# A change to a kernel

A Trainium2 kernel in raw Bass. Each change is traced through the code before it is run; then its result is given, and at the end why.

## The inputs

From the reference program:

~~~python
kernel_name = 'mk_decoder_preln_d1_seqx_r4_3bfc90'
~~~

The reference program's inputs, by name, type and shape:

~~~text
x: float32 [8, 256, 256]
ctx_1024: float32 [8, 256, 256]
L0_attn_in_proj_w: float32 [1160, 256]
L0_attn_conv_w: float32 [640, 4]
L0_attn_conv_b: float32 [640]
L0_attn_dt_bias: float32 [8]
L0_attn_A_log: float32 [8]
L0_attn_D: float32 [8]
L0_attn_ssm_norm_w: float32 [512]
L0_attn_out_proj_w: float32 [256, 512]
L0_attn_rms_w: float32 [256]
L0_attn_fc1_w: float32 [2048, 256]
L0_attn_fc2_w: float32 [256, 1024]
L0_xattn_igate_w: float32 [4, 768]
L0_xattn_igate_b: float32 [4]
L0_xattn_fgate_w: float32 [4, 768]
L0_xattn_fgate_b: float32 [4]
L0_xattn_out_w: float32 [256]
L0_ffn_w_gate: float32 [704, 256]
L0_ffn_w_up: float32 [704, 256]
L0_ffn_w_down: float32 [256, 704]
~~~

## The kernel

This version passes the check below. Parts that the changes do not touch are left out, as marked.

~~~python
from contextlib import ExitStack
import concourse.bass as bass
from concourse import mybir
F32 = mybir.dt.float32
I32 = mybir.dt.int32
BF16 = mybir.dt.bfloat16
ALU = mybir.AluOpType
ACT = mybir.ActivationFunctionType
AX = mybir.AxisListType
P = 128
B, S, D = 8, 256, 256
C = S // P
T = B * C
KD = D // P
DI = 2 * D
NH, HD, NS = 8, 64, 64
CONV = 4
NCH = (DI + 2 * NS) // P
DIN = 2 * DI + 2 * NS + NH
HM = 4 * D
KM = HM // P
XH, XD = 4, 64
FF = 704
KF = -(-FF // P)
GU_ROWS = 2 * FF // P
FFN_W = GU_ROWS * D + KD * FF
QB = 16
LN_EPS = 1e-5
GRID = 1.5 * 2.0 ** 22
SHRINK = 1.0 - 2.0 ** -22
MASKED = -1e30
LEAD = 8
COUNTS = {
    "project": ("x_in0 x_in1 ln_stats ln_mv ln_ve ln_rstd u_ready u_saved u_read uT_ps uT_ready uT_used xbc_ps "
        "xpad_ready conv_step conv_ready silu_ready xsT_ps xs_saved z_ps z_saved dt_ps dt_saved g_ps g_saved"),
    "scan": ("ramp_ready seg_ps seg_read decay_ready m_ready dtx_ready edtx_ready g01_ready y_ps dx_ready "
        "off_ready y_sum y_sum2 yg_ready ms_ready ms_mean rs_ready ygT_ps ygT_ready o_ps u2_ready ms2_ready "
        "ms2_mean rs2_ready xn_ready xnT_ps xnT_ready xu_ready"),
    "mlp": ("wq_step x_u k_in0 k_in1 fc1_ps gate_ready hid_ready fc2_ps x1_ready q_stats q_mv_ready q_ve_ready q_rstd_ready "
        "q_ready qT_ps qT_ready qT_kept gates_ps gates_saved"),
    "mlstm": ("half_ps r_in0 r_in1 in0 in1 v_in0 v_in1 arg0_ps arg1_ps w0_exp w1_exp qk_ps w_ready num_ps post h_read c_ready sq_ready v_ready "
        "v_mean v_rstd hn_ready hn_scaled x2_ready"),
    "ffn": ("f_stats f_mv_ready f_ve_ready f_rstd_ready xf_norm xq_step xT_ps xT_ready gu_ps sg_ready h_prod "
        "hq_step h_lifted x_lifted hT_ps hT_ready dn_ps y_ready y_out0 y_out1"),
}
class Shared:
    pass
def row(buf, i):
    return buf[:, bass.ds(i, 1), :].rearrange("p o c -> p (o c)")
def inner(ap, n):
    return ap.unsqueeze(len(ap.shape)).to_broadcast([*ap.shape, n])
def middle(ap, n):
    return ap.unsqueeze(1).to_broadcast([ap.shape[0], n, ap.shape[1]])
def carry(eng, m):
    eng.sem_inc(m.carried, 1)
def depth_of(stages):
    return max(lag for _, lag in stages)
def step(units, stages, s):
    for stage, lag in stages:
        if 0 <= s - lag < units:
            stage(s - lag, (s - lag) % 2)
def steady(eng, units, stages, start, end):
    loops = (end - start) // 2
    if loops:
        with eng.Fori(0, loops) as j:
            for q in range(2):
                for stage, lag in stages:
                    stage(2 * j + (start + q - lag), (start + q - lag) % 2)
    for s in range(start + 2 * loops, end):
        step(units, stages, s)
def pipeline(eng, units, stages):
    depth = depth_of(stages)
    for s in range(depth):
        step(units, stages, s)
# ... lines 75 to 91 stand in the diff
    ctx = ExitStack()
    with ctx:
        scope = [ctx]
        def sb(name, shape, dt=F32):
            return scope[-1].enter_context(nc.sbuf_tensor(name, shape, dt))
        def plain(names):
            return {n: ctx.enter_context(nc.semaphore(n)) for n in names.split()}
        def counting(names):
            made = plain(names)
            m.to_raise += made.values()
            return made
        ps = ctx.enter_context(nc.psum_tensor("ps", [P, 8, 512], F32))
        bank = [ps[:, k, :] for k in range(8)]
        m = Shared()
        m.nc, m.a, m.out, m.sb, m.plain, m.bank, m.ps = nc, a, out, sb, plain, bank, ps
        m.to_raise = []
        m.counts = {phase: counting(names) for phase, names in COUNTS.items()}
        m.carried = plain("carried")["carried"]
        m.later_in = plain("later_in")["later_in"]
        m.x_res = sb("x_res", [P, T, D])
        m.u_res = sb("u_res", [P, T, D])
        m.xnT = sb("xnT", [P, B, KD * S])
        m.w_out = sb("w_out", [P, DI // P, D])
        m.w_fc1 = sb("w_fc1", [P, KD, 2 * HM])
        m.norm_w = sb("norm_w", [P, DI // P])
        m.rms_w = sb("rms_w", [P, KD])
        m.conv_w = sb("conv_w", [P, NCH, CONV])
        m.conv_b = sb("conv_b", [P, NCH])
        m.head_c = sb("head_c", [P, 3, NH])
        m.gate_w = sb("gate_w", [P, 6, 2 * XH])
        m.gate_kv = sb("gate_kv", [P, KD, 2 * XH])
        m.gate_b = sb("gate_b", [P, 2 * XH])
        m.out_w = sb("out_w", [P, D])
        m.ident = sb("ident", [P, P])
        m.le = sb("le", [P, P])
        m.gt = sb("gt", [P, P])
        m.causal = sb("causal", [P, 3, P])
        m.ident_h = sb("ident_h", [P, P], BF16)
        m.masked_h = sb("masked_h", [P, P], BF16)
        m.minus_half = sb("minus_half", [P, 16])
        m.grid_bias = sb("grid_bias", [P, 1])
        m.minus_one = sb("minus_one", [P, P], BF16)
        def phase(*fns):
            inner_scope = ExitStack()
            with inner_scope:
                scope.append(inner_scope)
                for fn in fns:
                    if isinstance(fn, tuple):
                        phase(*fn)
                    else:
                        fn(m)
                scope.pop()
        def allot_mamba(m):
            m.zs = sb("zs", [P, T, DI])
            m.xs = sb("xs", [P, T, DI])
            m.scores = sb("scores", [P, B, 3 * P])
            m.dt_raw = sb("dt_raw", [P, T, NH])
            m.dt = sb("dt", [P, T, NH])
            m.da = sb("da", [P, T, NH])
            m.decay_to_end = sb("decay_to_end", [P, T, NH])
            m.decay_from_start = sb("decay_from_start", [P, T, NH])
        def allot_mlstm(m):
            m.w_fc2 = sb("w_fc2", [P, KM, D])
            m.w_gu = sb("w_gu", [P, KD, 2 * FF])
            m.w_dn = sb("w_dn", [P, KF, D])
            m.graw = sb("graw", [P, T, 2 * XH])
            m.a_tok = sb("a_tok", [P, C * B * XH])
            m.nm_tok = sb("nm_tok", [P, C * B * XH])
        def allot_ffn_w(m):
            m.ffn_w = sb("ffn_w", [P, FFN_W])
        phase(allot_mamba, (project,), (time_steps,), (scan,))
        if stop == "scan":
            phase(dump_u)
            return
        if stop == "mlp":
            phase(allot_mlstm, (allot_ffn_w, (mlp,), (gates,)), (dump,))
            return
        if stop == "mlstm":
            phase(allot_mlstm, (allot_ffn_w, (mlp,), (gates,)), (mixer_and_ffn,))
            return
        phase(allot_mlstm, (allot_ffn_w, (mlp,), (gates,)), (mixer_and_ffn,))
def dump(m):
    nc = m.nc
    s = m.plain("dumped")
    with nc.Block() as block:
        @block.sync
        def _(sp):
            sp.dma_start(m.out.rearrange("t p d -> p t d"), m.x_res[:]).then_inc(s["dumped"], 16)
            sp.wait_ge(s["dumped"], 16)
def dump_u(m):
    nc = m.nc
    s = m.plain("dumped added")
    with nc.Block() as block:
# ... lines 185 to 188 left out
        def _(sp):
            sp.wait_ge(s["added"], 1)
            sp.dma_start(m.out.rearrange("t p d -> p t d"), m.x_res[:]).then_inc(s["dumped"], 16)
            sp.wait_ge(s["dumped"], 16)
# ... lines 193 to 217 left out
def project(m):
# ... lines 219 to 239 left out
    with nc.Block() as block:
        @block.sync
        def _(sp):
            src = m.a["x"].rearrange("(t p) d -> p t d", p=P)
            def load_x(b, p):
                sp.wait_ge(x_in[p], LEAD + 8 * b - 8 * p)
                here = bass.ds(C * b, C)
                sp.dma_start(m.x_res[:, here, :], src[:, here, :]).then_inc(x_in[p], 16)
            pipeline(sp, B, [(load_x, 0)])
            for dst, name in m.LATER:
                sp.dma_start(dst[:], m.a[name]).then_inc(m.later_in, 16)
        @block.vector
        def _(dve):
# ... lines 253 to 271 left out
            def convolve(tiles):
                def stage(b, p):
                    dve.wait_ge(t["taps_in"], 16 * len(TAPS))
                    dve.wait_ge(s["silu_ready"], LEAD + NCH * (b - 1))
                    for tap in range(CONV):
                        for k in tiles:
# ... lines 278 to 285 left out
                            ins = dve.scalar_tensor_tensor(conv[:, p, k, :], xpad[:, p, k, tap:tap + S],
# ... lines 287 to 300 left out
            pipeline(dve, B, [(dt_rows, 3), (convolve([0, 1]), 2), (apply, 1), (convolve([2, 3]), 2), (scores, 3),
                              (convolve([4]), 2), (stats, 0)])
        @block.gpsimd
        def _(pool):
# ... lines 305 to 311 left out
            pipeline(pool, B, [(rstds, 0)])
        @block.tensor
        def _(pe):
# ... lines 315 to 362 left out
            pipeline(pe, B, [(channels, 2), (score, 3), (rows, 2), (turn_x(0), 3), (turn_u, 1), (turn_x(1), 3)])
        @block.scalar
        def _(act):
# ... lines 366 to 415 left out
            pipeline(act, B, [*both, (gate(0), 2), (gate(1), 2), (save_x(0), 3), (turned, 1), (save_x(1), 3),
                              (keep, 1)])
def time_steps(m):
    nc, sb, bank = m.nc, m.sb, m.bank
    W = T * NH
    flat = lambda t: t[:].rearrange("p t h -> p (t h)")
    neg_a = sb("neg_a", [P, NH])
    work = [sb(f"sp{k}", [P, W]) for k in range(4)]
    s = m.plain("ts_dve ts_act ts_pe")
    with nc.Block() as block:
        @block.vector
        def _(dve):
# ... lines 428 to 431 left out
            dve.tensor_tensor(m.da[:], m.dt[:], middle(neg_a[:], T), ALU.mult).then_inc(s["ts_dve"], 1)
# ... lines 433 to 446 left out
def softplus_steps(dve, done, exp_done, out, x, work, sign, before=0):
    absx, e, s2, acc = (w[:] for w in work)
    n = 0
    def step(ins):
        nonlocal n
        n += 1
        ins.then_inc(done, 1)
        dve.wait_ge(done, before + n)
    step(dve.scalar_tensor_tensor(absx, x, -1.0, x, ALU.mult, ALU.max))
    dve.wait_ge(exp_done, 1)
    step(dve.tensor_scalar(s2, e, 2.0, None, ALU.add))
    step(dve.reciprocal(acc, s2))
    step(dve.tensor_tensor(e, e, acc, ALU.mult))
    step(dve.tensor_tensor(s2, e, e, ALU.mult))
    TERMS = 8
    step(dve.tensor_scalar(acc, s2, 1.0 / (2 * TERMS + 1), None, ALU.mult))
    for k in range(TERMS - 1, 0, -1):
        step(dve.scalar_tensor_tensor(acc, acc, 1.0 / (2 * k + 1), s2, ALU.add, ALU.mult))
    step(dve.scalar_tensor_tensor(acc, acc, 1.0, e, ALU.add, ALU.mult))
    step(dve.tensor_scalar(absx, x, sign, 0.0, ALU.mult, ALU.max))
    step(dve.scalar_tensor_tensor(out, acc, 2.0, absx, ALU.mult, ALU.add))
    if sign < 0:
        step(dve.tensor_scalar(out, out, -1.0, None, ALU.mult))
    return n
def scan(m):
# ... lines 472 to 489 left out
    with nc.Block() as block:
        @block.gpsimd
        def _(pool):
# ... lines 493 to 520 left out
            pipeline(pool, B, [(ramps, 0), (skips, 1), (norm_gate, 2), (norm_sum, 4)])
        @block.tensor
        def _(pe):
# ... lines 524 to 570 left out
            pipeline(pe, B, [
# ... lines 572 to 575 left out
        def _(act):
# ... lines 577 to 616 left out
            pipeline(act, B, [
# ... lines 618 to 621 left out
        def _(dve):
# ... lines 623 to 666 left out
            pipeline(dve, B, [
# ... lines 668 to 672 left out
class Quantiser:
# ... lines 674 to 684 left out
    def step(self, k, unit, x):
        dve, done = self.dve, self.done
        away = self.lifted is not None
        blocks = lambda t: t.rearrange("p (n q) -> p n q", q=QB)
        v, g, amax, scale, inv = self.v[:], self.g[:], self.amax[:], self.scale[:], self.inv[:]
        base = LEAD + (self.STEPS_AWAY if away else self.STEPS) * unit
        if away and k == 5:
            return
        if k > 0 and not (away and k == 6):
            dve.wait_ge(done, base + (k if k <= 5 or not away else k - 1))
        if k == 0:
            dve.tensor_reduce(amax, blocks(x), AX.X, ALU.max, apply_absolute_value=True).then_inc(done, 1)
        elif k == 1:
            dve.tensor_scalar(scale, amax, 1.0 / 6.0, 1e-12, ALU.mult, ALU.max).then_inc(done, 1)
        elif k == 2:
            dve.reciprocal(inv, scale).then_inc(done, 1)
        elif k == 3:
            dve.scalar_tensor_tensor(blocks(v), inner(inv, QB), SHRINK, blocks(x), ALU.mult, ALU.mult).then_inc(done, 1)
        elif k == 4:
            dve.tensor_scalar(g.bitcast(I32), v.bitcast(I32), 0x7F800000, None, ALU.bitwise_and).then_inc(done, 1)
        elif k == 5:
            dve.tensor_scalar(g, g, 1.0, GRID, ALU.max, ALU.mult).then_inc(done, 1)
        elif k == 6:
            if away:
                dve.wait_ge(self.lifted, LEAD + unit + 1)
            dve.scalar_tensor_tensor(v, g, self.lift, v, ALU.add, ALU.add).then_inc(done, 1)
        elif k == 7:
            dve.scalar_tensor_tensor(v, g, self.lift, v, ALU.add, ALU.subtract).then_inc(done, 1)
        else:
            dve.scalar_tensor_tensor(blocks(x), blocks(v), -1.0, inner(scale, QB), ALU.mult, ALU.mult).then_inc(done, 1)
def mlp(m):
# ... lines 716 to 728 left out
    UNIT = FFN_W // B
    wq = Quantiser(nc.vector, s["wq_step"], "wq", sb, UNIT)
    k_in = (s["k_in0"], s["k_in1"])
    with nc.Block() as block:
        @block.sync
        def _(sp):
            sp.dma_start(m.w_fc2[:], m.a["w_fc2"]).then_inc(t["fc2_in"], 16)
            def load_k(b, p):
                sp.wait_ge(s["gates_ps"], LEAD + b - 1)
                sp.dma_start(kT[:, p, :, :], m.a["ctxT"][:, :, bass.ds(b * S, S)]).then_inc(k_in[p], 16)
            pipeline(sp, B, [(load_k, 0)])
        @block.tensor
        def _(pe):
# ... lines 742 to 780 left out
            pipeline(pe, B, [
# ... lines 782 to 784 left out
        def _(act):
# ... lines 786 to 796 left out
            pipeline(act, B, [
# ... lines 798 to 800 left out
        def _(pool):
# ... lines 802 to 811 left out
            pipeline(pool, B, [(add_mamba, 0), (rstds, 1)])
        @block.vector
        def _(dve):
# ... lines 815 to 850 left out
            def weights(first, end):
                def stage(b, p):
# ... lines 853 to 855 left out
                    for k in range(first, end):
                        wq.step(k, b, m.ffn_w[:, bass.ds(b * UNIT, UNIT)])
# ... lines 858 to 860 left out
            pipeline(dve, B, [
                (pair(0), 0), (weights(0, 3), 1), (pair(1), 0), (weights(3, 5), 1), (pair(2), 0), (weights(5, 7), 1),
                (pair(3), 0), (weights(7, 9), 1), (residual, 1), (gate_rows, 2), (norm, 1)])
def gates(m):
    nc, sb, bank = m.nc, m.sb, m.bank
    ROWS = B * XH
# ... lines 867 to 889 left out
    with nc.Block() as block:
# ... lines 891 to 894 left out
        def _(dve):
# ... lines 896 to 902 left out
            def step(ins):
                nonlocal n
                n += 1
                ins.then_inc(s["gt_dve"], 1)
                dve.wait_ge(s["gt_dve"], n)
            dve.wait_ge(s["gt_pe"], 1)
            dve.tensor_copy(igT[:], bank[0][0:ROWS, 0:S])
            step(dve.tensor_copy(lfT[:], bank[1][0:ROWS, 0:S]))
            dve.wait_ge(s["gt_ones"], 1)
            step(dve.tensor_tensor_scan(cs[:], ones[:], lfT[:], 0.0, ALU.mult, ALU.add))
            step(dve.scalar_tensor_tensor(aT[:], cs[:], -1.0, lfT[:], ALU.mult, ALU.add))
            step(dve.tensor_tensor(aT[:], aT[:], igT[:], ALU.add))
            step(dve.tensor_tensor_scan(R[:], aT[:], aT[:], -3e38, ALU.max, ALU.max))
            step(dve.tensor_tensor(nm[:], cs[:], R[:], ALU.add))
            m.nm_at = n
            step(dve.tensor_copy(parts[:, 0, :], R[:]))
            step(dve.tensor_tensor(rest[:, 0, :], R[:], parts[:, 0, :], ALU.subtract))
            step(dve.tensor_copy(parts[:, 1, :], rest[:, 0, :]))
            step(dve.tensor_tensor(rest[:, 1, :], rest[:, 0, :], parts[:, 1, :], ALU.subtract))
            step(dve.tensor_copy(parts[:, 2, :], rest[:, 1, :]))
            m.parts_at = n
            dve.tensor_scalar(m.out_w[:], m.out_w[:], 1.0, None, ALU.add)
            dve.wait_ge(s["gt_pe"], 2)
            dve.tensor_copy(m.a_tok[:], bank[2][:, 0:C * ROWS])
            dve.tensor_scalar(m.nm_tok[:], bank[3][:, 0:C * ROWS], 1e-8, None, ALU.add)
        @block.scalar
        def _(act):
            act.wait_ge(s["gt_dve"], 2)
            act.activation(work[1][:], work[0][:], ACT.Exp, scale=-1.0).then_inc(s["gt_act"], 1)
            def save(n):
                dst = groups[n][1]
                act.wait_ge(s["w_turned"], n + 1)
                act.activation(dst, bank[4 + n % 4][0:dst.shape[0], 0:dst.shape[1]], ACT.Copy).then_inc(s["w_saved"], 1)
            for n in range(BETWEEN):
                save(n)
            act.wait_ge(s["gt_dve"], m.nm_at)
            act.activation(nm[:], nm[:], ACT.Exp, scale=-1.0).then_inc(s["gt_act"], 1)
            for n in range(BETWEEN, len(groups)):
                save(n)
        @block.sync
        def _(sp):
            sp.wait_ge(s["gt_dve"], m.parts_at)
            sp.dma_start(m.rows_dram, parts[:]).then_inc(s["gt_row"], 16)
            sp.wait_ge(s["gt_row"], 16)
        @block.tensor
        def _(pe):
            pe.wait_ge(s["gt_dve"], m.lf_at)
            for c in range(C):
                pe.transpose(bank[0][0:ROWS, c * P:(c + 1) * P], ig[:, c, :], m.ident[:])
                last = pe.transpose(bank[1][0:ROWS, c * P:(c + 1) * P], lf[:, c * ROWS:(c + 1) * ROWS], m.ident[:])
            last.then_inc(s["gt_pe"], 1)
            def turn(n):
                if n >= 4:
                    pe.wait_ge(s["w_saved"], n - 3)
                for k, src in enumerate(groups[n][0]):
                    last = pe.transpose(bank[4 + n % 4][0:src.shape[1], k * P:(k + 1) * P], src, m.ident[:])
                last.then_inc(s["w_turned"], 1)
            for n in range(BETWEEN):
                turn(n)
            pe.wait_ge(s["gt_act"], 2)
            for c in range(C):
                pe.transpose(bank[2][:, c * ROWS:(c + 1) * ROWS], aT[:, c * P:(c + 1) * P], m.ident[0:ROWS, 0:ROWS])
                last = pe.transpose(bank[3][:, c * ROWS:(c + 1) * ROWS], nm[:, c * P:(c + 1) * P],
                                    m.ident[0:ROWS, 0:ROWS])
            last.then_inc(s["gt_pe"], 1)
            for n in range(BETWEEN, len(groups)):
                turn(n)
def mixer_and_ffn(m):
    nc, sb, bank, ps = m.nc, m.sb, m.bank, m.ps
    rmax = sb("rmax", [P, 2, XH * S], BF16)
    v = sb("v", [P, 2, C, XH * (XD + 1)])
    kT = sb("kT2", [P, 2, KD, S])
    qT = sb("qT2", [P, 2, KD, S])
    w0 = sb("w0", [P, 2, XH, S])
    w1 = sb("w1", [P, 2, XH, P])
    den = sb("den", [P, 2, C * XH])
    h = sb("h", [P, 2, C * XH, XD])
    sq = sb("sq", [P, C * XH, XD])
    mu = sb("h_mean", [P, C * XH])
    var = sb("var", [P, 2, C * XH])
    rv = sb("rv", [P, 2, C * XH])
# ... lines 984 to 990 stand in the diff
        return ap.rearrange("p (c h) -> p c h", c=C)
    HALF = FF // 2
    st = sb("f_st", [P, 2, 6])
    mv = sb("f_mv", [P, 2, 2])
    ve = sb("f_ve", [P, 2, 1])
    rstd = sb("f_rstd", [P, 2, 1])
    xf = sb("xf", [P, 2, D])
    xT = sb("xT", [P, 2, KD * P])
    sg = sb("sg", [P, FF])
    hf = sb("hf", [P, 2, FF])
    hT = sb("hT", [P, 2, KF, P])
    y = sb("y", [P, 2, D])
    f = m.counts["ffn"]
    y_out = (f["y_out0"], f["y_out1"])
    xq = Quantiser(nc.vector, f["xq_step"], "xq", sb, D, f["x_lifted"])
    hq = Quantiser(nc.vector, f["hq_step"], "hq", sb, FF, f["h_lifted"])
    with nc.Block() as block:
        @block.sync
        def _(sp):
            def load_r(b, p):
                sp.wait_ge(s["arg1_ps"], LEAD + b - 1)
                carry(sp, m)
                sp.dma_start(rmax[0:3, p, :].rearrange("j (h t) -> j h t", h=XH),
                             m.rows_dram[bass.ds(b * XH, XH), :, :].rearrange("h j t -> j h t")).then_inc(r_in[p], 16)
            def load_qk(b, p):
                sp.wait_ge(s["qk_ps"], LEAD + C * (b - 1))
                carry(sp, m)
                sp.dma_start(kT[:, p, :, :], m.a["ctxT"][:, :, bass.ds(b * S, S)]).then_inc(arrived[p], 16)
                sp.dma_start(qT[:, p, :, :].rearrange("p k t -> p (k t)"), row(m.xnT, b)).then_inc(arrived[p], 16)
            def load_v(b, p):
                sp.wait_ge(s["num_ps"], LEAD + b - 1)
                carry(sp, m)
                for c in range(C):
                    sp.dma_start(v[:, p, c, :].rearrange("p (h e) -> p h e", h=XH)[:, :, 0:XD],
                                 m.a["ctx"][bass.ds((C * b + c) * P, P), :].rearrange("p (h e) -> p h e", h=XH))\
                      .then_inc(v_in[p], 16)
            sp.wait_ge(t["ones_set"], 1)
            def store(t, p):
                sp.wait_ge(f["y_ready"], LEAD + t + 1)
                sp.dma_start(m.out[bass.ds(t, 1), :, :].rearrange("o p d -> (o p) d"), y[:, p, :])\
# ... lines 1031 to 1037 stand in the diff
        def _(pe):
            def args(b, p):
                pe.wait_ge(r_in[p], LEAD + 8 * b + (16 - 8 * p))
                pe.wait_ge(s["w0_exp"], LEAD + b)
                r = rmax[:, p, :].rearrange("j (k par t) -> j par k t", par=2, k=2)
                for par in range(2):
                    pe.matmul(bank[par][:].rearrange("p (k t) -> p k t", k=2), m.minus_one[:], r[:, par], start=True,
                              stop=False, skip_group_check=True)
                    last = pe.matmul(bank[par][:].rearrange("p (k t) -> p k t", k=2)[:, :, 0:P], m.ident_h[:],
                                     middle(m.masked_h[:], 2), start=False, stop=True, skip_group_check=True)
                last.then_inc(s["arg0_ps"], 1)
                pe.wait_ge(s["w1_exp"], LEAD + b)
                for par in range(2):
                    pe.matmul(bank[2][:, par * S:(par + 1) * S].rearrange("p (k t) -> p k t", k=2), m.minus_one[:],
                              r[:, par, :, P:S], start=(par == 0), stop=False, skip_group_check=True)
                pe.matmul(bank[2][:].rearrange("p (h t) -> p h t", h=XH), m.ident_h[:], middle(m.masked_h[:], XH),
                          start=False, stop=True, skip_group_check=True).then_inc(s["arg1_ps"], 1)
            def scores(b, p, c, par):
                width = S - c * P
                lanes = slice(XD * par, XD * par + XD)
                to = bank[3 + par] if c == 0 else bank[5][:, par * S:]
                for k in range(KD):
                    last = pe.matmul(to[:, k * width:(k + 1) * width], kT[lanes, p, k, c * P:(c + 1) * P],
                                     qT[lanes, p, k, c * P:S], start=True, stop=True)
                return last
            def scores0(b, p):
                pe.wait_ge(s["w_ready"], LEAD + C * (b - 1) + 1)
                pe.wait_ge(arrived[p], LEAD + 2 * (8 * b + (16 - 8 * p)))
                scores(b, p, 0, 0)
                scores(b, p, 0, 1).then_inc(s["qk_ps"], 1)
            def scores1_even(b, p):
                pe.wait_ge(s["w_ready"], LEAD + C * b)
                scores(b, p, 1, 0).then_inc(s["half_ps"], 1)
            def scores1_odd(b, p):
                pe.wait_ge(s["half_ps"], LEAD + b + 1)
                scores(b, p, 1, 1).then_inc(s["qk_ps"], 1)
            def sums(b, p):
                pe.wait_ge(s["w_ready"], LEAD + C * (b + 1))
                pe.wait_ge(s["h_read"], LEAD + b)
                pe.wait_ge(v_in[p], LEAD + C * (8 * b + (16 - 8 * p)))
                for hd in range(XH):
                    i = 2 * (hd % 2) + hd // 2
                    cols = slice(hd * (XD + 1), (hd + 1) * (XD + 1))
                    pe.matmul(bank[6][:, cols], w0[:, p, i, 0:P], v[:, p, 0, cols], start=True, stop=True)
                    pe.matmul(bank[7][:, cols], w0[:, p, i, P:S], v[:, p, 0, cols], start=True, stop=False)
                    last = pe.matmul(bank[7][:, cols], w1[:, p, i, :], v[:, p, 1, cols], start=False,
                                     stop=True)
                last.then_inc(s["num_ps"], 1)
            def turn_x(t, p):
                pe.wait_ge(f["xq_step"], LEAD + Quantiser.STEPS_AWAY * (t + 1))
                pe.wait_ge(f["xT_ready"], LEAD + t)
                pe.wait_ge(s["w0_exp"], LEAD + B)
                for k in range(KD):
                    last = pe.transpose(bank[0][:, k * P:(k + 1) * P], xf[:, p, k * P:(k + 1) * P], m.ident[:])
                last.then_inc(f["xT_ps"], 1)
            def gate_up(t, p):
                pe.wait_ge(f["xT_ready"], LEAD + t + 1)
                pe.wait_ge(f["h_prod"], LEAD + t)
                pe.wait_ge(s["w1_exp"], LEAD + B)
                pe.wait_ge(s["w_ready"], LEAD + C * B)
                for j in range(4):
                    for k in range(KD):
                        last = pe.matmul(bank[1 + j][:, 0:HALF], xT[:, p, k * P:(k + 1) * P],
                                         m.w_gu[:, k, j * HALF:(j + 1) * HALF], start=(k == 0), stop=(k == KD - 1))
                last.then_inc(f["gu_ps"], 1)
            def turn_h(t, p):
                pe.wait_ge(f["hq_step"], LEAD + Quantiser.STEPS_AWAY * (t + 1))
                pe.wait_ge(f["hT_ready"], LEAD + t)
                pe.wait_ge(s["h_read"], LEAD + B)
                for k in range(KF):
                    w = min(P, FF - k * P)
                    last = pe.transpose(bank[5 + k // 4][0:w, (k % 4) * P:(k % 4 + 1) * P],
                                        hf[:, p, k * P:k * P + w], m.ident[:])
                last.then_inc(f["hT_ps"], 1)
            def down(t, p):
                pe.wait_ge(f["hT_ready"], LEAD + t + 1)
                pe.wait_ge(f["y_ready"], LEAD + t)
                for k in range(KF):
                    w = min(P, FF - k * P)
                    last = pe.matmul(bank[7][:, 0:D], hT[0:w, p, k, :], m.w_dn[0:w, k, :], start=(k == 0),
                                     stop=(k == KF - 1))
# ... lines 1119 to 1125 stand in the diff
                for c, (w, src_ps, done) in enumerate(((w0, s["arg0_ps"], s["w0_exp"]), (w1, s["arg1_ps"], s["w1_exp"]))):
                    act.wait_ge(s["num_ps"], LEAD + b - 1)
                    act.wait_ge(src_ps, LEAD + b + 1)
                    carry(act, m)
                    width = S - c * P
                    for i in range(XH):
                        par, k = i // 2, i % 2
                        src = bank[par][:, k * S:(k + 1) * S] if c == 0 else bank[2][:, i * P:(i + 1) * P]
                        at = c * B * XH + 2 * k + par
                        last = act.activation(w[:, p, i, :], src, ACT.Exp,
                                              bias=m.a_tok[:, bass.ds(b * XH + at, 1)])
                    last.then_inc(done, 1)
            def squares(b, p):
                act.wait_ge(s["c_ready"], LEAD + b + 1)
                act.wait_ge(s["v_ready"], LEAD + b)
                act.activation(sq[:].rearrange("p g e -> p (g e)"), h[:, p, :, :].rearrange("p g e -> p (g e)"),
                               ACT.Square).then_inc(s["sq_ready"], 1)
            def turned_h(t, p):
                act.wait_ge(f["hT_ps"], LEAD + t + 1)
                act.wait_ge(f["dn_ps"], LEAD + t - 1)
                flat = hT[:, p, :, :].rearrange("p k t -> p (k t)")
                w = FF - (KF - 1) * P
                act.activation(flat[:, 0:4 * P], bank[5][:], ACT.Copy)
                act.activation(flat[:, 4 * P:5 * P], bank[6][:, 0:P], ACT.Copy)
                act.activation(flat[0:w, 5 * P:6 * P], bank[6][0:w, P:2 * P], ACT.Copy).then_inc(f["hT_ready"], 1)
            def silu(t, p):
                act.wait_ge(f["gu_ps"], LEAD + t + 1)
                act.wait_ge(f["h_prod"], LEAD + t)
                act.activation(sg[:].rearrange("p (j n) -> p j n", j=2), ps[:, 1:3, 0:HALF], ACT.Silu)\
                   .then_inc(f["sg_ready"], 1)
            def turned_x(t, p):
                act.wait_ge(f["xT_ps"], LEAD + t + 1)
                act.wait_ge(f["gu_ps"], LEAD + t - 1)
                act.activation(xT[:, p, :], bank[0][:, 0:KD * P], ACT.Copy).then_inc(f["xT_ready"], 1)
            def lift_h(t, p):
                act.wait_ge(f["hq_step"], LEAD + Quantiser.STEPS_AWAY * t + 5)
                act.activation(hq.g[:], hq.g[:], ACT.Relu, bias=m.grid_bias[:], scale=GRID).then_inc(f["h_lifted"], 1)
            def lift_x(t, p):
                act.wait_ge(f["xq_step"], LEAD + Quantiser.STEPS_AWAY * t + 5)
# ... lines 1165 to 1171 stand in the diff
                n = C * b + c
                w, done = ((w0, s["w0_exp"]), (w1, s["w1_exp"]))[c]
                dve.wait_ge(s["qk_ps"], LEAD + n + 1)
                dve.wait_ge(done, LEAD + b + 1)
                for k in range(2 if c == 0 else 1):
                    mine = (w[:, p, 2 * k:2 * k + 2, :] if c == 0 else w[:, p, :, :]).rearrange("p k t -> p (k t)")
                    last = dve.scalar_tensor_tensor(mine, bank[3 + k if c == 0 else 5][:], XD ** -0.5, mine, ALU.mult,
                                                    ALU.mult)
                last.then_inc(s["w_ready"], 1)
            def normalise(b, p):
                sums = ps[:, 6:8, 0:XH * (XD + 1)].rearrange("p c (h e) -> p c h e", e=XD + 1)
                d = both(den[:, p, :])
                dve.wait_ge(s["num_ps"], LEAD + b + 1)
                dve.wait_ge(s["x2_ready"], LEAD + C * (b - 1))
                STEPS = 5
                base = LEAD + STEPS * b
                dve.tensor_scalar(d, sums[:, :, :, XD], -1.0, None, ALU.mult).then_inc(s["post"], 1)
                dve.wait_ge(s["post"], base + 1)
                dve.tensor_tensor(d, sums[:, :, :, XD], d, ALU.max).then_inc(s["post"], 1)
                dve.wait_ge(s["post"], base + 2)
                nm = m.nm_tok[:].rearrange("p (c r) -> p c r", c=C)[:, :, bass.ds(b * XH, XH)]
                dve.scalar_tensor_tensor(d, d, 1e-8, nm, ALU.add, ALU.max).then_inc(s["post"], 1)
                dve.wait_ge(s["post"], base + 3)
                dve.reciprocal(den[:, p, :], den[:, p, :]).then_inc(s["post"], 1)
                dve.wait_ge(s["post"], base + 4)
                hp = h[:, p, :, :]
                for c in range(C):
                    last = dve.tensor_tensor(hp[:, c * XH:(c + 1) * XH, :], sums[:, c, :, 0:XD],
                                             inner(den[:, p, c * XH:(c + 1) * XH], XD), ALU.mult)
                last.then_inc(s["h_read"], 1)
                dve.wait_ge(s["h_read"], LEAD + b + 1)
                dve.tensor_reduce(mu[:], hp, AX.X, ALU.add).then_inc(s["post"], 1)
                dve.wait_ge(s["post"], base + 5)
                dve.scalar_tensor_tensor(hp, inner(mu[:], XD), -1.0 / XD, hp, ALU.mult, ALU.add).then_inc(s["c_ready"], 1)
            def variance(b, p):
                dve.wait_ge(s["sq_ready"], LEAD + b + 1)
                dve.wait_ge(s["v_rstd"], LEAD + b - 1)
                dve.tensor_reduce(var[:, p, :], sq[:], AX.X, ALU.add).then_inc(s["v_ready"], 1)
            def scale(b, p):
                dve.wait_ge(s["v_rstd"], LEAD + b + 1)
                hp = h[:, p, :, :]
                dve.tensor_tensor(hp, hp, inner(rv[:, p, :], XD), ALU.mult).then_inc(s["hn_ready"], 1)
            def tile_stats(t, p):
                dve.wait_ge(s["x2_ready"], LEAD + t + C - p)
                carry(dve, m)
                dve.bn_stats(st[:, p, :], row(m.x_res, t)).then_inc(f["f_stats"], 1)
                dve.wait_ge(f["f_stats"], LEAD + t + 1)
                carry(dve, m)
                dve.bn_aggr(mv[:, p, :], st[:, p, :]).then_inc(f["f_mv_ready"], 1)
            def norm(t, p):
                dve.wait_ge(f["f_rstd_ready"], LEAD + t + 1)
                dve.wait_ge(f["xT_ps"], LEAD + t - 1)
                dve.tensor_scalar(xf[:, p, :], row(m.x_res, t), mv[:, p, 0:1], rstd[:, p, :], ALU.subtract, ALU.mult)\
                   .then_inc(f["xf_norm"], 1)
            def product(t, p):
                dve.wait_ge(f["sg_ready"], LEAD + t + 1)
                dve.wait_ge(f["hT_ps"], LEAD + t - 1)
                dve.tensor_tensor(hf[:, p, :].rearrange("p (j n) -> p j n", j=2), ps[:, 3:5, 0:HALF],
                                  sg[:].rearrange("p (j n) -> p j n", j=2), ALU.mult).then_inc(f["h_prod"], 1)
            def step_x(k):
                def stage(t, p):
                    if k == 0:
                        dve.wait_ge(f["xf_norm"], LEAD + t + 1)
                        dve.wait_ge(f["xq_step"], LEAD + Quantiser.STEPS_AWAY * t)
                    xq.step(k, t, xf[:, p, :])
                return stage
            def step_h(k):
                def stage(t, p):
                    if k == 0:
                        dve.wait_ge(f["h_prod"], LEAD + t + 1)
                        dve.wait_ge(f["hq_step"], LEAD + Quantiser.STEPS_AWAY * t)
                    hq.step(k, t, hf[:, p, :])
                return stage
            def output(t, p):
                dve.wait_ge(f["dn_ps"], LEAD + t + 1)
                dve.wait_ge(y_out[p], LEAD + 8 * t - 8 * p)
                dve.tensor_tensor(y[:, p, :], row(m.x_res, t), bank[7][:, 0:D], ALU.add).then_inc(f["y_ready"], 1)
            first = [stage for k in range(5) for stage in ((step_h(k), 3), (step_x(k), 1))]
# ... lines 1250 to 1256 stand in the diff
                pool.wait_ge(s["v_ready"], LEAD + b + 1)
                pool.wait_ge(s["hn_ready"], LEAD + b - 1)
                carry(pool, m)
                pool.tensor_scalar(var[:, p, :], var[:, p, :], 1.0 / XD, LN_EPS, ALU.mult, ALU.add).then_inc(s["v_mean"], 1)
                pool.wait_ge(s["v_mean"], LEAD + b + 1)
                pool.tensor_tensor(rv[:, p, :], var[:, p, :], m.minus_half[:, 0:C * XH], ALU.pow).then_inc(s["v_rstd"], 1)
            def residual(b, p):
                pool.wait_ge(s["hn_ready"], LEAD + b + 1)
                rows = h[:, p, :, :].rearrange("p (c h) e -> p c (h e)", c=C)
                pool.tensor_tensor(rows, rows, middle(m.out_w[:], C), ALU.mult).then_inc(s["hn_scaled"], 1)
                pool.wait_ge(s["hn_scaled"], LEAD + b + 1)
                here = m.x_res[:, bass.ds(C * b, C), :]
                pool.tensor_tensor(here, here, rows, ALU.add).then_inc(s["x2_ready"], C)
            pool.memset(rmax[:], 0.0)
            pool.memset(v[:], 1.0).then_inc(t["ones_set"], 1)
            def tile_rstd(t, p):
                pool.wait_ge(f["f_mv_ready"], LEAD + t + 1)
                carry(pool, m)
                pool.tensor_scalar(ve[:, p, :], mv[:, p, 1:2], LN_EPS, None, ALU.add).then_inc(f["f_ve_ready"], 1)
                pool.wait_ge(f["f_ve_ready"], LEAD + t + 1)
# ... lines 1277 to 1283 stand in the diff
    from concourse.bass_utils import run_bass_kernel_spmd
    x = {k: np.asarray(v) for k, v in inputs.items()}
    def columns(w):
        n, k = w.shape
        kt = -(-k // P)
        full = np.zeros((kt * P, n), w.dtype)
        full[:k] = w.T
        return full.reshape(kt, P, n).transpose(1, 0, 2)
    def tiles(v):
        return v.reshape(-1, P, *v.shape[1:]).swapaxes(0, 1)
    def spread(v):
        return np.broadcast_to(v, (P, *v.shape))
    ctx = x["ctx_1024"].reshape(T * P, D)
    arrays = {
        "x": x["x"].reshape(T * P, D),
        "ctx": ctx,
        "ctxT": columns(ctx),
        "w_in": columns(x["L0_attn_in_proj_w"]),
        "conv_w": tiles(x["L0_attn_conv_w"]),
        "conv_b": tiles(x["L0_attn_conv_b"]),
        "head_c": spread(np.stack([x["L0_attn_dt_bias"], x["L0_attn_A_log"], x["L0_attn_D"]])),
        "norm_w": tiles(x["L0_attn_ssm_norm_w"]),
        "rms_w": tiles(x["L0_attn_rms_w"]),
        "w_out": columns(x["L0_attn_out_proj_w"]),
        "w_fc1": columns(x["L0_attn_fc1_w"]),
        "w_fc2": columns(x["L0_attn_fc2_w"]),
        "gate_w": columns(np.concatenate([x["L0_xattn_igate_w"], x["L0_xattn_fgate_w"]])),
        "gate_b": spread(np.concatenate([x["L0_xattn_igate_b"], x["L0_xattn_fgate_b"]])),
        "out_w": spread(x["L0_xattn_out_w"]),
        "ffn_w": np.concatenate([tiles(np.concatenate([x["L0_ffn_w_gate"], x["L0_ffn_w_up"]])).reshape(P, -1),
                                 tiles(x["L0_ffn_w_down"]).reshape(P, -1)], axis=1),
    }
    arrays = {f"in_{k}": np.ascontiguousarray(v) for k, v in arrays.items()}
    nc = bacc.Bacc("TRN2", target_bir_lowering=False, num_devices=1)
    aps = {k[3:]: nc.dram_tensor(k, v.shape, mybir.dt.from_np(v.dtype), kind="ExternalInput").ap()
           for k, v in arrays.items()}
    out = nc.dram_tensor("out", (T, P, D), F32, kind="ExternalOutput").ap()
    build(nc, aps, out, STOP)
    r = run_bass_kernel_spmd(nc, [arrays], core_ids=[0])
    return r.results[0]["out"].reshape(B, S, D)
STOP = None
~~~

## The check

Each version is built for the chip and then run in the instruction-level simulator with its race detector on. The run must end, and the outputs must be finite and agree with the reference within bounds. A version can fail by a data race, a semaphore race, a deadlock, NaN or inf, wrong values, a read of memory that it has not written, or a refusal by the build. The simulator fills memory that was never written with NaN and refuses most reads of bytes that still belong to an earlier tile.

## Change 1, to the kernel above

~~~diff
--- before.py
+++ after.py
@@ -75,17 +75,15 @@
     steady(eng, units, stages, depth, units)
     for s in range(units, units + depth):
         step(units, stages, s)
-def pipelines(eng, units, stages, next_units, next_stages, overlap):
-    depth = depth_of(stages) if stages else 0
+def pipelines(eng, units, stages, next_units, next_stages, early, overlap):
+    depth = depth_of(stages)
     for s in range(depth):
         step(units, stages, s)
-    if stages:
-        steady(eng, units, stages, depth, units)
+    steady(eng, units, stages, depth, units - early)
     for s in range(overlap):
-        step(units, stages, units + s)
+        step(units, stages, units - early + s)
         step(next_units, next_stages, s)
-    if next_stages:
-        steady(eng, next_units, next_stages, overlap, next_units)
+    steady(eng, next_units, next_stages, overlap, next_units)
     for s in range(next_units, next_units + overlap):
         step(next_units, next_stages, s)
 def build(nc, a, out, stop=None):
@@ -984,7 +982,7 @@
     s = m.counts["mlstm"]
     arrived = (s["in0"], s["in1"])
     r_in = (s["r_in0"], s["r_in1"])
-    OVERLAP = 5
+    EARLY, OVERLAP = 2, 5
     v_in = (s["v_in0"], s["v_in1"])
     t = m.plain("ones_set")
     def both(ap):
@@ -1031,7 +1029,7 @@
                   .then_inc(y_out[p], 16)
             mixer = [(load_r, 0), (load_qk, 0), (load_v, 0)]
             forward = [(store, 0)]
-            pipelines(sp, B, mixer, T, forward, OVERLAP)
+            pipelines(sp, B, mixer, T, forward, EARLY, OVERLAP)
             for each in y_out:
                 sp.wait_ge(each, LEAD + 16 * (T // 2))
         @block.tensor
@@ -1119,7 +1117,7 @@
                 last.then_inc(f["dn_ps"], 1)
             mixer = [(args, 0), (scores0, 0), (scores1_even, 0), (sums, 1), (scores1_odd, 0)]
             forward = [(turn_h, 4), (gate_up, 2), (down, 4), (turn_x, 1)]
-            pipelines(pe, B, mixer, T, forward, OVERLAP)
+            pipelines(pe, B, mixer, T, forward, EARLY, OVERLAP)
         @block.scalar
         def _(act):
             def exps(b, p):
@@ -1165,7 +1163,7 @@
                 act.activation(xq.g[:], xq.g[:], ACT.Relu, bias=m.grid_bias[:], scale=GRID).then_inc(f["x_lifted"], 1)
             mixer = [(exps, 0), (squares, 1)]
             forward = [(turned_h, 4), (lift_h, 3), (lift_x, 1), (silu, 2), (turned_x, 1)]
-            pipelines(act, B, mixer, T, forward, OVERLAP)
+            pipelines(act, B, mixer, T, forward, EARLY, OVERLAP)
         @block.vector
         def _(dve):
             def weights(b, p, c):
@@ -1250,7 +1248,7 @@
             last = [stage for k in range(6, 9) for stage in ((step_h(k), 3), (step_x(k), 1))]
             mixer = [(lambda b, p: weights(b, p, 0), 0), (variance, 2), (normalise, 1), (lambda b, p: weights(b, p, 1), 0), (scale, 2)]
             forward = [(product, 3), (norm, 1), *first, (output, 5), (tile_stats, 0), *last]
-            pipelines(dve, B, mixer, T, forward, OVERLAP)
+            pipelines(dve, B, mixer, T, forward, EARLY, OVERLAP)
         @block.gpsimd
         def _(pool):
             def rstds(b, p):
@@ -1277,7 +1275,7 @@
                 pool.tensor_tensor(rstd[:, p, :], ve[:, p, :], m.minus_half[:, 0:1], ALU.pow).then_inc(f["f_rstd_ready"], 1)
             mixer = [(rstds, 2), (residual, 2)]
             forward = [(tile_rstd, 0)]
-            pipelines(pool, B, mixer, T, forward, OVERLAP)
+            pipelines(pool, B, mixer, T, forward, EARLY, OVERLAP)
 def kernel(**inputs):
     import numpy as np
     import concourse.bacc as bacc
~~~

### Trace

1. The diff, hunk by hunk.
   - `pipelines`: adds `early`, drops the `if stages` and `if next_stages` guards, ends the first steady part at `units - early`, and runs the overlap's first-pipeline steps from `units - early + s`.
   - `mixer_and_ffn`: `OVERLAP = 5` becomes `EARLY, OVERLAP = 2, 5`.
   - Calls on sp, pe, act, dve and pool: each passes `EARLY`. No buffer, bank, shape or semaphore changes. What moves is the issue order on all five queues.

2. Is every mixer unit still issued?
   - B = 8, so the steady part ends before step 6, and the overlap runs mixer steps 6, 7, 8, 9, 10.
   - The deepest mixer lag is 2 (dve `variance` and `scale`, pool `rstds` and `residual`), whose last step is 7 + 2 = 9. All are covered.
   - dve starts at depth 2: (6-2)//2 = 2 loops cover steps 2 to 5. pe and act start at 1: 2 loops cover 1 to 4, and step 5 goes through `step`. sp starts at 0: 3 loops cover 0 to 5. Counts and parities agree.

3. Is every forward unit issued?
   - T = 16. Overlap steps are 0 to 4, then steady 5 to 15, then steps 16 to 20.
   - The deepest lag is 5 (`output`), whose last step is 15 + 5 = 20. In steady, s - lag is at least 0. Complete.
   - No call passes an empty stage list, so the dropped guards matter nowhere.

4. Early statistics on dve.
   - At s = 0, after mixer step 6, `tile_stats(0)` waits `x2_ready` at LEAD+0+2-0 = LEAD+2, that is `residual(0)`, issued by pool at its step 2.
   - At s = 4, tile 4 needs LEAD+6, `residual(2)`. Mixer step 6 on pool already holds `residual(4)`.
   - Each wait covers the tile read, so the reads of `x_res` are ordered after their writer.

5. Do the forward matmuls now meet live mixer banks?
   - pe at s = 1 issues mixer step 7 (`args(7)`, scores of 7, `sums(6)`) and then `turn_x(0)` into bank 0. It waits `w0_exp` at LEAD+B, so the last exps have left banks 0 and 1.
   - `gate_up(0)` at s = 2 writes banks 1 to 4 after `w1_exp` LEAD+8 and `w_ready` LEAD+16.
   - `turn_h(0)` at s = 4 uses banks 5 and 6 after `h_read` LEAD+8, and bank 7 in `down` follows it. Bank reuse is guarded by these absolute counts.

6. Could pe and dve block each other at s = 1, supposing all loads arrive?
   - `turn_x(0)` waits `xq_step` for unit 0. dve at s = 1 first runs mixer step 7, where `normalise(6)` waits `num_ps` LEAD+7, that is `sums(6)`. pe issues `sums(6)` before `turn_x(0)`.
   - dve `norm(0)` needs `f_rstd_ready`, from pool `tile_rstd(0)` at s = 0, after `tile_stats(0)`.
   - ACT `lift_x(0)` follows `exps(7)` and `squares(6)`. The latter waits `c_ready` from `normalise(6)`.
   - `sums(7)`, behind `turn_x(0)`, is needed only by dve step 8. No cycle arises among these engines by themselves.

7. sp by hand. Its lists are `mixer = [(load_r, 0), (load_qk, 0), (load_v, 0)]` and `forward = [(store, 0)]`.
   - Steady issues the loads of units 0 to 5.
   - s = 0: `step(units, stages, 6)` issues the loads of unit 6. Then `step(next_units, next_stages, 0)` issues `store(0)`, because lag 0 passes `0 <= 0 < 16`.
   - s = 1: the loads of unit 7, then `store(1)`.
   - In the old order, steps 8 and later held no sp loads, so every load preceded `store(0)`. Now the three load stages of unit 7 stand behind it.

8. What does `store(0)` wait for? `sp.wait_ge(f["y_ready"], LEAD + t + 1)`, that is LEAD+1.
   - Counts start raised by LEAD, as the passing waits of the form LEAD + b require. Only `output` raises `y_ready`, by `.then_inc(f["y_ready"], 1)`.
   - `output(0)` waits `dn_ps` LEAD+1, raised by `down(0)`. `down(0)` waits `hT_ready` LEAD+1, after `turn_h(0)`, which needs hq steps, which need `h_prod`, `sg_ready` and `gu_ps`, from `gate_up(0)`.

9. Can `gate_up(0)` run without the loads of unit 7?
   - It waits `w_ready` at LEAD + C*B = LEAD+16, meaning `weights(7, 1)`, and `w1_exp` at LEAD+8, meaning `exps(7)`.
   - `exps(7)` waits `arg0_ps` and `arg1_ps` at LEAD+8, from `args(7)`.
   - `args(7)` has p = 1 and waits `r_in[1]` at LEAD + 56 + 8 = LEAD+64. The loads into it are units 1, 3, 5, 7, at 16 each. With unit 7 unissued it stands at LEAD+48.
   - So `args(7)` never starts.

10. Could pe pass it another way? `args(7)` comes before `turn_x(0)` in pe program order, so no forward work on pe begins at all. The same holds for dve, whose `weights(7, 0)` waits `qk_ps` LEAD+15. The cycle is closed: sp `store(0)` → `output(0)` → `down(0)` → `gate_up(0)` → `args(7)` → `load_r(7)`, which sits on sp behind `store(0)`.
    - The wait on sp is an instruction of that engine's one stream, and the later `dma_start` calls come after it, so no DMA reordering can free them.

11. Does anything fail before this? Through mixer step 6 and forward step 0, waits are those of steps 4 to 6. `tile_stats(0)` and `tile_rstd(0)` touch `st`, `mv`, `ve` and `rstd`, which are forward-only buffers. Nothing fails in that stretch.

12. Weighing. Shifting the compute engines appears sound, but sp carries its store at lag 0, while `output` has lag 5 on dve. With `EARLY` = 2, the store of tile 0 precedes the loads of mixer unit 7. The block depends on program order alone, so it should happen on every schedule. The forecast is a hang, with sp waiting on `y_ready` and pe on `r_in1`.

Verdict before the run: it deadlocks (chance of passing: 2 in 100).

### Result

The version deadlocked.

~~~text
DeadlockException: Deadlock detected!
simulate(): machine quiescent with 5 timeline(s) still parked — deadlock:
  Core 0: PE waits for SP, SP waits for DVE, DVE waits for PE.
  The program has branches, so an instruction said to be still to come may never run.
  Core 0: PE is stuck at I-4875 (EventSemaphore, just before kernel.py:1042): r_in1 (Sem174) is 56 and must be >= 72. SP I-4589 (DMACopy, kernel.py:1011) would add 16, but comes 2 instructions after I-4586, where SP is stuck.
  Core 0: SP is stuck at I-4586 (DMACopy, kernel.py:1028): y_ready (Sem213) is 8 and must be >= 9. DVE I-6113 (TensorTensor, kernel.py:1246) would add 1, but comes 145 instructions after I-5835, where DVE is stuck; 7 more instructions would add to it.
  Core 0: DVE is stuck at I-5835 (EventSemaphore, just before kernel.py:1176): qk_ps (Sem183) is 22 and must be >= 23. PE I-4889 (Matmult, kernel.py:1058) would add 1, but comes 12 instructions after I-4875, where PE is stuck; 1 more instruction would add to it.
  Core 0: ACT is stuck at I-5444 (EventSemaphore, just before kernel.py:1133): arg0_ps (Sem179) is 15 and must be >= 16. PE I-4879 (Matmult, kernel.py:1044) would add 1, but comes 4 instructions after I-4875, where PE is stuck.
  Core 0: PL is stuck at I-6487 (EventSemaphore, just before kernel.py:1258): v_ready (Sem190) is 13 and must be >= 14. DVE I-5840 (TensorReduce, kernel.py:1207) would add 1, but comes 4 instructions after I-5835, where DVE is stuck; 2 more instructions would add to it.
~~~

## Trying a fix

Steps 7 to 10 found it: PE's r_in1 is 56 of 72, lacking the 16 of `load_r(7)`, while SP sits in `store(0)` with y_ready 8 of 9. All loads must precede `store(0)`; passing 0 as `early` on sp alone supplies that.

~~~diff
--- before.py
+++ after.py
@@ -1030,5 +1030,5 @@
             mixer = [(load_r, 0), (load_qk, 0), (load_v, 0)]
             forward = [(store, 0)]
-            pipelines(sp, B, mixer, T, forward, EARLY, OVERLAP)
+            pipelines(sp, B, mixer, T, forward, 0, OVERLAP)
             for each in y_out:
                 sp.wait_ge(each, LEAD + 16 * (T // 2))
~~~

With `early` 0, sp issues units 0 to 7 before `store(0)`, as in the passing order. Unit 7's last load needs only `sums(5)`, which precedes all forward work on pe, so no new cycle forms. The compute engines keep `EARLY` = 2. The remaining risk is a race among them that the hang hid, yet `w0_exp`, `w1_exp`, `w_ready` and `h_read` are awaited at final counts before banks are reused. A pass is likely. Chance of passing: 91 in 100.

The patched version passed the check.

The pass confirms the cause for the simulator; the patched version was not run on a chip. It cures the fault: `early` is 0 on sp alone, and the four compute queues keep `EARLY` = 2. Only sp's share of the shift goes, and `store(0)` could not have run before unit 7's loads anyway. A later lag for `store` in sp's `forward` list is another place to mend.

## Why change 1 failed

The deciding rule is that one engine's stream runs in program order, so a wait in it holds back the loads behind it. Before the change, all eight units' loads preceded the first store. A chip would be harmed too (not run): the Trainium skill's page on DMA bandwidth and descriptors says that a wait is taken on the issuing sequencer before dispatch.

The trace in hindsight. The forecast was right, and steps 7 to 10 decided it.

Step 10 is false in "The same holds for dve": `tile_stats` has lag 0, so DVE issues `tile_stats(0)` at s = 0, before it parks in `weights(7, 0)`.

Step 11 is false in "Nothing fails in that stretch": `store(0)` is itself forward step 0 on SP, and SP parks there. The other engines park in mixer step 7.

The patched version, in which the compute engines keep the change's order, settles the doubts of steps 4 to 6 for the simulator: the early statistics, the bank reuse and the order between PE and DVE raised nothing. The starting value of 8 in step 8 rested on left-out lines: it was inferred from the waits, and the first message bears it out.

To carry over. When two software pipelines are overlapped earlier, check on each queue, the DMA queue included, that no next-pipeline stage waits on work that needs an instruction, such as a load, still behind it. A store at lag 0 whose producer has lag 5 is safe only once every load on the store's own queue that its producer needs, directly or through other engines, has been issued.
